# A change to a kernel

A Trainium2 kernel in raw Bass. Each change is traced through the code before it is run; then its result is given, and at the end why.

## The inputs

From the reference program:

~~~python
kernel_name = 'mk_flamingo_gated_d2_seqx_r2_9564f7'
~~~

The reference program's inputs, by name, type and shape:

~~~text
x: float32 [2, 1024, 512]
ctx_512: float32 [2, 2048, 256]
g_xattn: float32 [2]
g_ffn: float32 [2]
L0_xattn_Wk: float32 [512, 512]
L0_xattn_bk: float32 [512]
L0_xattn_Wq: float32 [512, 512]
L0_xattn_bq: float32 [512]
L0_xattn_Wv: float32 [512, 512]
L0_xattn_bv: float32 [512]
L0_xattn_Wck: float32 [256, 512]
L0_xattn_bck: float32 [512]
L0_xattn_Wcq: float32 [512, 512]
L0_xattn_bcq: float32 [512]
L0_xattn_Wcv: float32 [256, 512]
L0_xattn_bcv: float32 [512]
L0_xattn_Wp: float32 [512, 512]
L0_xattn_bp: float32 [512]
L0_ffn_Ws: float32 [512, 8]
L0_ffn_bs: float32 [8]
L0_ffn_W1: float32 [8, 512, 2048]
L0_ffn_b1: float32 [8, 2048]
L0_ffn_W2: float32 [8, 2048, 512]
L0_ffn_b2: float32 [8, 512]
L1_xattn_Wq: float32 [512, 512]
L1_xattn_bq: float32 [512]
L1_xattn_Wk: float32 [256, 512]
L1_xattn_bk: float32 [512]
L1_xattn_Wv: float32 [256, 512]
L1_xattn_bv: float32 [512]
L1_xattn_Wo: float32 [512, 512]
L1_xattn_bo: float32 [512]
L1_ffn_Wr: float32 [512, 8]
L1_ffn_W1: float32 [8, 512, 2048]
L1_ffn_b1: float32 [8, 2048]
L1_ffn_W2: float32 [8, 2048, 512]
L1_ffn_b2: float32 [8, 512]
~~~

## The kernel

This version passes the check below. Parts that the changes do not touch are left out, as marked.

~~~python
from contextlib import ExitStack
import concourse.bass as bass
import numpy as np
from concourse import mybir
F32 = mybir.dt.float32
F32R = mybir.dt.float32r
BF16 = mybir.dt.bfloat16
FP16 = mybir.dt.float16
I32 = mybir.dt.int32
ALU = mybir.AluOpType
ACT = mybir.ActivationFunctionType
AX = mybir.AxisListType
# ... lines 13 to 28 left out
class Phase:
# ... lines 30 to 34 left out
    def __exit__(self, *what):
        if self.sems and what[0] is None and self.name != "keep":
# ... lines 37 to 49 left out
def constants(nc, keep, g_xattn, g_ffn):
# ... lines 51 to 56 left out
    with Phase(nc, "const") as ph:
# ... lines 58 to 60 left out
        filled, made, loaded, done, ends = (ph.sem(x) for x in ("filled", "made", "loaded", "done", "ends"))
        with nc.Block() as block:
# ... lines 63 to 92 left out
            def _(act):
                act.wait_ge(loaded, 2 * DMA)
                act.activation(c["tanhg"][:, :], c["gates"][:, :], ACT.Tanh).then_inc(ends, 1)
                act.wait_ge(ends, 1)
    return c
def project(nc, name, c, src, tokens, width, norm, rows_out, cols_out):
# ... lines 99 to 101 left out
    RING = 4
# ... lines 103 to 131 left out
        before = [sum(stores[q] for q in range(k % RING, k, RING)) for k in range(units)]
# ... lines 133 to 321 left out
class Job:
# ... lines 323 to 341 left out
    def adds(self, step=None):
        below = [kb for kb in self.pooled if step is None or kb < step * STEP]
        return max(0, len(below) - 1)
class Plan:
    def __init__(self, units):
# ... lines 347 to 352 left out
        self.job_of = [j for j, job in enumerate(self.jobs) for _ in range(job.steps)]
        self.first_of = [min(j.first for j in self.jobs if j.u == u) for u in range(len(units))]
        self.last_of = [max(j.last for j in self.jobs if j.u == u) for u in range(len(units))]
        self.groups = [(j, g) for j, job in enumerate(self.jobs) for g in range(len(job.groups))]
# ... lines 357 to 380 left out
        at = {g: m for m, gs in self.groups_at.items() for g in gs}
        self.max_at = [at[self.groups_before[j + 1] - 1] for j in range(len(self.jobs))]
        self.turn_at = {m: [] for m in range(-1, n)}
        for j, job in enumerate(self.jobs):
            m = self.max_at[j]
            self.turn_at[m + 2 if m >= 0 and m + 2 < n else -1 if m < 0 else m].append(j)
            assert m < 0 or m + 2 < job.first
# ... lines 388 to 403 left out
    def ends(self, m):
        j = self.job_of[m]
        return j if self.jobs[j].last == m else None
def attention(nc, name, c, units):
    plan = Plan(units)
    jobs, N_STEPS, N_JOBS = plan.jobs, plan.steps, len(plan.jobs)
    KEYS = max(u.keys for u in units)
    RING, SC, DEEP, BUFS = 3, 3, 4, 2
    ROWS = GH * QB // P
    with Phase(nc, name) as ph:
        KS = [ph.sb(f"keys{b}", [P, GH, KEYS], F32R) for b in range(BUFS)]
        QS = [ph.sb(f"queries{b}", [P, GH, T], F32R) for b in range(BUFS)]
        VS = [ph.sb(f"values{b}", [P, KEYS // P, P]) for b in range(BUFS)]
        KN = [ph.sb(f"keysn{b}", [P, KEYS], F32R) for b in range(BUFS)]
        QN = [ph.sb(f"queriesn{b}", [P, T], F32R) for b in range(BUFS)]
# ... lines 419 to 423 left out
        both = [ph.sb(f"both{d}", [P, 2, QB]) for d in range(DEEP)]
# ... lines 425 to 432 left out
        (scored, exped, valued, max_ready, max_read, top_ready, job_done, drained, inverted, normed, added,
         ones_set) = (ph.sem(x) for x in ("scored", "exped", "valued", "max_ready", "max_read", "top_ready",
                                          "job_done", "drained", "inverted", "normed", "added", "ones_set"))
        flat_in = [ph.sem(f"flat_in{b}") for b in range(BUFS)]
        stack_in = [ph.sem(f"stack_in{b}") for b in range(BUFS)]
# ... lines 438 to 440 left out
        def load_flat(sp, u, piece):
            unit, b = units[u], u % BUFS
            if piece == 0:
                sp.dma_start(KN[b][:, 0:unit.keys].bitcast(F32), unit.k_src[unit.row, :, 0, :]).then_inc(flat_in[b], DMA)
            else:
                sp.dma_start(QN[b][:, :].bitcast(F32), unit.q_src[unit.row, :, 0, :]).then_inc(flat_in[b], DMA)
        def load_stack(sp, u, piece):
            unit, b = units[u], u % BUFS
            row, t = piece % 3, unit.keys // P // 4
            if piece < 3:
                half = (0, 1, 0)[row]
                sp.dma_start(KS[b][row * HD:(row + 1) * HD, :, 0:unit.keys].bitcast(F32),
                             unit.k_src[unit.row, :, half, :].rearrange("(h d) n -> d h n", d=HD)
                             ).then_inc(stack_in[b], DMA)
            elif piece < 6:
                half = (0, 0, 1)[row]
                sp.dma_start(QS[b][row * HD:(row + 1) * HD, :, :].bitcast(F32),
                             unit.q_src[unit.row, :, half, :].rearrange("(h d) n -> d h n", d=HD)
                             ).then_inc(stack_in[b], DMA)
            else:
                k0 = (piece - 6) * t
                sp.dma_start(VS[b][:, k0:k0 + t, :],
                             unit.v_src[unit.row, k0 * P:(k0 + t) * P, :].rearrange("(t p) f -> p t f", p=P)
                             ).then_inc(stack_in[b], DMA)
        with nc.Block() as block:
            @block.sync
            def _(sp):
                def set_row(j):
                    job = jobs[j]
                    sp.wait_ge(exped, plan.turn_item[j] + 1)
                    if job.u >= BUFS:
                        sp.wait_ge(valued, plan.last_of[job.u - BUFS] + 1)
                    q0 = job.qb * QB
                    for t in range(QB // P):
                        sp.dma_start(QS[job.u % BUFS][3 * HD:3 * HD + 1, :, q0 + t * P:q0 + (t + 1) * P].bitcast(F32),
                                     topT[t * GH:(t + 1) * GH, j % 2, :].bitcast(F32)
                                     ).then_inc(row_set[j % DEEP], DMA)
                def take_den(j):
                    d = j % DEEP
                    sp.wait_ge(drained, j + 1)
                    sp.dma_start(den[d][:, :], both[d][0:P:HD, 1, :]).then_inc(den_in[d], DMA)
                def put_inv(j):
                    d = j % DEEP
                    sp.wait_ge(inverted, j + 1)
                    sp.dma_start(rows[d].rearrange("h (r q) -> (h r) q", r=HD), inv[d][:, :]).then_inc(inv_out[d], DMA)
                def take_over(j):
                    d = j % DEEP
                    sp.wait_ge(inv_out[d], DMA * (j // DEEP + 1))
                    for h in range(GH):
                        sp.dma_start(over[d][h * HD:(h + 1) * HD, :], rows[d][h, :].partition_broadcast(HD)
                                     ).then_inc(over_in[d], DMA)
                def store(j):
                    d, job = j % DEEP, jobs[j]
                    sp.wait_ge(normed, j + 1)
                    sp.dma_start(job.unit.y_dst[job.unit.row, :, job.qb * QB:(job.qb + 1) * QB], y[d][:, :]
                                 ).then_inc(y_out[d], DMA)
                for piece in range(FLAT):
                    load_flat(sp, 0, piece)
                for piece in range(STACK):
                    load_stack(sp, 0, piece)
                for piece in range(FLAT):
                    load_flat(sp, 1, piece)
                for j in plan.turn_at[-1]:
                    set_row(j)
                for piece in range(STACK):
                    load_stack(sp, 1, piece)
                for m in range(N_STEPS + 8):
                    for back, move in ((2, take_den), (3, put_inv), (4, take_over), (7, store)):
                        if 0 <= m - back < N_STEPS and plan.ends(m - back) is not None:
                            move(plan.ends(m - back))
                    for j in plan.turn_at.get(m, ()):
                        set_row(j)
                    for u in range(len(units) - BUFS):
                        piece = m - max(plan.unit_max_at[u], 0) - 1
                        if 0 <= piece < FLAT:
                            sp.wait_ge(max_ready, plan.unit_groups[u])
                            load_flat(sp, u + BUFS, piece)
                        for piece in range(2 * (m - plan.last_of[u] - 1), 2 * (m - plan.last_of[u])):
                            if 0 <= piece < STACK:
                                sp.wait_ge(valued, plan.last_of[u] + 1)
                                load_stack(sp, u + BUFS, piece)
                for d in range(DEEP):
                    sp.wait_ge(y_out[d], DMA * len(range(d, N_JOBS, DEEP)))
            @block.gpsimd
# ... lines 525 to 530 stand in the diff
                    if j >= DEEP:
                        pool.wait_ge(y_out[d], DMA * (j // DEEP))
                    pool.tensor_tensor(y[d][:, :], both[d][:, 0, :], over[d][:, :], ALU.mult).then_inc(normed, 1)
                for m in range(N_STEPS + 8):
                    if 0 <= m - 6 < N_STEPS and plan.ends(m - 6) is not None:
                        normalize(plan.ends(m - 6))
                    if m >= N_STEPS:
                        continue
                    j = plan.job_of[m]
                    job, s = jobs[j], m - jobs[j].first
                    here = [kb for kb in job.pooled if kb // STEP == s]
                    k = plan.adds(m)
                    ps = psums[:, j % 2, :, :]
                    for kb in here:
                        at = probs[:, m % RING, kb % STEP, :, :]
                        if kb == job.pooled[0]:
                            continue
                        pool.wait_ge(exped, plan.item[m, 2 * (kb % STEP) + 1] + 1)
                        if kb == job.pooled[1]:
                            if j >= 2:
                                pool.wait_ge(job_done, j - 1)
                            pool.tensor_tensor(ps, probs[:, m % RING, 0, :, :], at, ALU.add).then_inc(added, 1)
                        else:
                            pool.wait_ge(added, k)
                            pool.tensor_tensor(ps, ps, at, ALU.add).then_inc(added, 1)
                        k += 1
            @block.tensor
            def _(pe):
                def maxima(k):
                    j, g = plan.groups[k]
                    job, (t, part, cols, masked) = jobs[j], jobs[j].groups[g]
                    b = job.u % BUFS
                    if job.qb == 0 and g == 0:
                        pe.wait_ge(flat_in[b], FLAT * DMA * (job.u // BUFS + 1))
                    if k:
                        pe.wait_ge(max_read, k)
                    q0 = (job.qb * (QB // P) + t) * P
                    for h in range(GH):
                        rows_h = slice(h * HD, (h + 1) * HD)
                        mm = pe.matmul(mx[:, h, 0:cols], QN[b][rows_h, q0:q0 + P],
                                       KN[b][rows_h, part * BLK:part * BLK + cols], start=True, stop=True)
                    if masked:
                        for h in range(GH):
                            mm = pe.matmul(mx[:, h, cols - P:cols], c["identr"][:, :], c["maskq"][:, :],
                                           start=False, stop=True, skip_group_check=True)
                    mm.then_inc(max_ready, 1)
                def turn(j):
                    item = plan.turn_item[j]
                    pe.wait_ge(top_ready, j + 1)
                    if item >= SC:
                        pe.wait_ge(exped, item - SC + 1)
                    pe.transpose(sc[0:ROWS, item % SC, 0:P], top[:, j % 2, :], c["ident"][:, :]).then_inc(scored, 1)
                def scores(m, i):
                    j, item = plan.job_of[m], plan.item[m, i]
                    job = jobs[j]
# ... lines 586 to 591 stand in the diff
                        pe.wait_ge(exped, item - SC + 1)
                    kb, n0, masked = job.blocks[(m - job.first) * STEP + i // 2]
                    for half in range(2):
                        h = 2 * (i % 2) + half
                        out = sc[:, item % SC, half * QB:(half + 1) * QB]
                        mm = pe.matmul(out[:, n0:], KS[b][0:3 * HD + 1, h, kb * P:(kb + 1) * P],
                                       QS[b][0:3 * HD + 1, h, job.qb * QB + n0:(job.qb + 1) * QB], start=True, stop=True)
                        if masked:
                            mm = pe.matmul(out[:, n0:n0 + P], c["identr"][:, :], c["maskk"][:, :],
                                           start=False, stop=True, skip_group_check=True)
                    mm.then_inc(scored, 1)
                def values(m, i):
                    j = plan.job_of[m]
                    job = jobs[j]
                    b = job.u % BUFS
                    pe.wait_ge(exped, plan.item[m, 2 * i + 1] + 1)
                    if m == job.first and i == 0 and j:
                        pe.wait_ge(drained, j)
                    kb, n0, _ = job.blocks[(m - job.first) * STEP + i]
                    for h in range(GH):
                        mm = pe.matmul(acc[h * HD:(h + 1) * HD, 0, n0:], VS[b][:, kb, h * HD:(h + 1) * HD],
                                       probs[:, m % RING, i, h, n0:], start=kb == 0,
                                       stop=kb == len(job.blocks) - 1, skip_group_check=True)
                    if kb not in job.pooled:
                        for h in range(GH):
                            mm = pe.matmul(acc[h * HD:(h + 1) * HD, 1, n0:], c["onesf"][:, 0:HD],
                                           probs[:, m % RING, i, h, n0:], start=False, stop=False,
                                           skip_group_check=True)
                    if i < STEP - 1:
                        return
                    mm.then_inc(valued, 1)
                    if m == job.last:
                        if job.pooled:
                            pe.wait_ge(added, plan.adds(m + 1))
                            for h in range(GH):
                                mm = pe.matmul(acc[h * HD:(h + 1) * HD, 1, :], c["onesf"][:, 0:HD],
                                               psums[:, j % 2, h, :], start=False, stop=True, skip_group_check=True)
                            mm.then_inc(job_done, 1)
# ... lines 630 to 636 stand in the diff
                    turn(j)
                for m in range(N_STEPS + 1):
                    if m < N_STEPS:
                        scores(m, 0)
                        scores(m, 1)
                        for k in plan.groups_at[m]:
                            maxima(k)
                    if m:
                        values(m - 1, 0)
                    if m < N_STEPS:
                        scores(m, 2)
                        for j in plan.turn_at[m]:
                            turn(j)
                        scores(m, 3)
                    if m:
                        values(m - 1, 1)
            @block.scalar
            def _(act):
                def turned(j):
                    item = plan.turn_item[j]
                    act.wait_ge(scored, item + 1)
                    if j >= 2:
                        act.wait_ge(row_set[(j - 2) % DEEP], ROW * DMA * ((j - 2) // DEEP + 1))
                    act.activation(topT[:, j % 2, :], sc[0:ROWS, item % SC, 0:P], ACT.Copy, scale=-1.0
                                   ).then_inc(exped, 1)
                def exponent(m, i):
                    job, item = jobs[plan.job_of[m]], plan.item[m, i]
                    _, n0, _ = job.blocks[(m - job.first) * STEP + i // 2]
                    if m >= RING and i == 0:
                        act.wait_ge(valued, m - RING + 1)
                        if plan.adds(m - RING + 1):
                            act.wait_ge(added, plan.adds(m - RING + 1))
                    act.wait_ge(scored, item + 1)
                    heads = slice(2 * (i % 2), 2 * (i % 2) + 2)
                    act.activation(probs[:, m % RING, i // 2, heads, n0:],
                                   sc[:, item % SC, :].rearrange("p (h q) -> p h q", q=QB)[:, :, n0:],
                                   ACT.Exp, scale=SCALE).then_inc(exped, 1)
                def drain(j):
                    d = j % DEEP
                    act.wait_ge(job_done, j + 1)
                    if j >= DEEP:
                        act.wait_ge(normed, j - DEEP + 1)
                    act.activation(both[d][:, :, :], acc[:, :, :], ACT.Copy).then_inc(drained, 1)
                for j in plan.turn_at[-1]:
                    turned(j)
                for m in range(N_STEPS + 1):
# ... lines 683 to 694 stand in the diff
                    j, g = plan.groups[k]
                    t, part, cols, _ = jobs[j].groups[g]
                    dve.wait_ge(max_ready, k + 1)
                    dve.tensor_reduce(parts[j % DEEP][:, :, t, part], mx[:, :, 0:cols], AX.X, ALU.max
                                      ).then_inc(max_read, 1)
                    if g == len(jobs[j].groups) - 1:
                        dve.wait_ge(max_read, k + 1)
                        if j >= 2:
                            dve.wait_ge(exped, plan.turn_item[j - 2] + 1)
                        dve.tensor_reduce(top[:, j % 2, :].rearrange("p (t h) -> p h t", h=GH),
                                          parts[j % DEEP][:, :, :, 0:jobs[j].parts], AX.X, ALU.max
                                          ).then_inc(top_ready, 1)
                def invert(j):
                    d = j % DEEP
                    dve.wait_ge(den_in[d], DMA * (j // DEEP + 1))
                    if j >= DEEP:
                        dve.wait_ge(inv_out[d], DMA * (j // DEEP))
                    dve.reciprocal(inv[d][:, :], den[d][:, :]).then_inc(inverted, 1)
                for k in plan.groups_at[-1]:
                    reduce(k)
                for m in range(N_STEPS + 3):
                    if m < N_STEPS:
                        for k in plan.groups_at[m]:
                            reduce(k)
                    if 0 <= m - 2 < N_STEPS and plan.ends(m - 2) is not None:
                        invert(plan.ends(m - 2))
def out_stage(nc, name, c, yT, w_out, b_out, gate, res, dst, xn_dst, w_router, b_router, logits):
    C, NT, J = D // P, BLK // P, T // BLK
    with Phase(nc, name) as ph:
        wo = ph.sb("wo", [P, C, D])
        bo = ph.sb("bo", [P, D])
        wr = ph.sb("wr", [P, C, E])
        br = ph.sb("br", [P, E])
        yin = [ph.sb(f"yin{n}", [P, C, BLK]) for n in range(len(yT))]
        yt = ph.sb("yt", [P, C, BLK]) if len(yT) > 1 else yin[0]
        y_ready = ph.sem("y_ready")
        xres = ph.sb("xres", [P, NT, D])
        xnew = ph.sb("xnew", [P, NT, D])
        tmp = ph.sb("tmp", [P, NT, D])
        xn = ph.sb("xn", [P, NT, D])
        xT = ph.sb("xT", [P, C, BLK])
        stats = ph.sb("stats", [P, NT, 6])
        mv = ph.sb("mv", [P, NT, 2])
        std = ph.sb("std", [P, NT])
        rstd = ph.sb("rstd", [P, NT])
        bank = [ph.ps(f"bank{n}") for n in range(4)]
        turn = [ph.ps(f"turn{n}") for n in range(2)]
        lg = ph.ps("lg", (P, NT, E))
        (weights, y_in, res_in, used, product, sum_ready, stats_ready, var_ready, std_ready, rstd_ready, xn_ready,
         turned, xT_ready, routed, copied, x_stored, xn_stored, cleared) = (
            ph.sem(x) for x in ("weights", "y_in", "res_in", "used", "product", "sum_ready", "stats_ready",
                                "var_ready", "std_ready", "rstd_ready", "xn_ready", "turned", "xT_ready", "routed",
                                "copied", "x_stored", "xn_stored", "cleared"))
        banks_read = ph.sem("banks_read")
        n_weights = 4 if b_router is not None else 3
        BLOCKS = B * J
        with nc.Block() as block:
            @block.sync
            def _(sp):
                sp.dma_start(wo[:, :, :], w_out.rearrange("(c p) n -> p c n", p=P)).then_inc(weights, DMA)
                sp.dma_start(bo[:, :], b_out.partition_broadcast(P)).then_inc(weights, DMA)
                sp.dma_start(wr[:, :, :], w_router.rearrange("(c p) n -> p c n", p=P)).then_inc(weights, DMA)
                if b_router is not None:
                    sp.dma_start(br[:, :], b_router.partition_broadcast(P)).then_inc(weights, DMA)
                def rows(tensor, i):
                    return tensor[i * BLK:(i + 1) * BLK, :].rearrange("(t p) d -> p t d", p=P)
                for i in range(BLOCKS + 1):
                    if i < BLOCKS:
                        if i > 0:
                            if len(yT) > 1:
                                sp.wait_ge(y_ready, i)
                            else:
                                sp.wait_ge(product, i * NT)
                        for tile, y in zip(yin, yT):
                            sp.dma_start(tile[:, :, :], y[i // J * NG:(i // J + 1) * NG, :,
                                                          i % J * BLK:(i % J + 1) * BLK]
                                         .rearrange("g p n -> p g n")).then_inc(y_in, DMA)
                        if i > 0:
                            sp.wait_ge(sum_ready, i)
                        sp.dma_start(xres[:, :, :], rows(res, i)).then_inc(res_in, DMA)
# ... lines 775 to 822 left out
            def _(dve):
                dve.sem_inc(xT_ready, 2)
                dve.sem_inc(copied, 1)
                if b_router is None:
# ... lines 827 to 1034 left out
def experts(nc, name, c, xn, acc, index, weight, k, w1, b1, w2, b2, gelu):
# ... lines 1036 to 1040 left out
    RING, GF = 4, 2 * BLK // k
    AHEAD = RING - 1
    TURNS = {HALF + 1: range(0, C // 2), HALF + 2: range(C // 2, C)}
    with Phase(nc, name) as ph:
# ... lines 1045 to 1079 left out
        with nc.Block() as block:
# ... lines 1081 to 1172 left out
            def _(act):
# ... lines 1174 to 1191 left out
                def body(e, last):
                    for m in range(CHUNKS):
# ... lines 1194 to 1196 left out
                        if split[0] is not None:
# ... lines 1198 to 1211 left out
            def _(dve):
# ... lines 1213 to 1230 left out
                def body(e, last):
                    for m in range(CHUNKS):
# ... lines 1233 to 1235 left out
                        if split[0] is not None:
# ... lines 1237 to 1331 left out
~~~

## The check

Each version is built for the chip and then run in the instruction-level simulator with its race detector on. The run must end, and the outputs must be finite and agree with the reference within bounds. A version can fail by a data race, a semaphore race, a deadlock, NaN or inf, wrong values, a read of memory that it has not written, or a refusal by the build. The simulator fills memory that was never written with NaN and refuses most reads of bytes that still belong to an earlier tile.

## Change 1, to the kernel above

~~~diff
--- before.py
+++ after.py
@@ -525,6 +525,7 @@
             def _(pool):
                 for b in range(BUFS):
                     pool.memset(KS[b][3 * HD:3 * HD + 1, :, :].bitcast(F32), 1.0).then_inc(ones_set, 1)
+                pool.wait_ge(ones_set, BUFS)
                 def normalize(j):
                     d = j % DEEP
                     pool.wait_ge(over_in[d], GH * DMA * (j // DEEP + 1))
@@ -586,6 +587,7 @@
                     b = job.u % BUFS
                     if m == job.first and i == 0:
                         if job.qb == 0:
+                            pe.wait_ge(ones_set, min(job.u + 1, BUFS))
                             pe.wait_ge(stack_in[b], STACK * DMA * (job.u // BUFS + 1))
                         pe.wait_ge(row_set[j % DEEP], ROW * DMA * (j // DEEP + 1))
                     if item >= SC:
@@ -630,7 +632,6 @@
                         else:
                             pe.wait_ge(valued, m + 1)
                             pe.sem_inc(job_done, 1)
-                pe.wait_ge(ones_set, BUFS)
                 for k in plan.groups_at[-1]:
                     maxima(k)
                 for j in plan.turn_at[-1]:
@@ -683,12 +684,12 @@
                     if m < N_STEPS:
                         for i in range(3):
                             exponent(m, i)
-                    if m and plan.ends(m - 1) is not None:
-                        drain(plan.ends(m - 1))
                     if m < N_STEPS:
                         for j in plan.turn_at[m]:
                             turned(j)
                         exponent(m, 3)
+                    if m and plan.ends(m - 1) is not None:
+                        drain(plan.ends(m - 1))
             @block.vector
             def _(dve):
                 def reduce(k):
~~~

### Trace

1. The hunks in order.
 - Pool: `pool.wait_ge(ones_set, BUFS)` is added after the two memsets of KS row `3 * HD`.
 - PE `scores`: `pe.wait_ge(ones_set, min(job.u + 1, BUFS))` is added at a unit's first job.
 - PE top level: `pe.wait_ge(ones_set, BUFS)` before the early maxima is removed.
 - ACT: `drain` (acc to `both[d]`, `drained`) moves behind `turned` and `exponent(m, 3)`.

2. Pool wait. Before it stand two memsets, b=0 and b=1, each with `.then_inc(ones_set, 1)`. BUFS is 2, so the count reaches 2 from Pool alone. Nothing the memsets need lies behind the wait, and it cannot hang.

3. Who reads KS row `3 * HD`? Only `scores`, through `KS[b][0:3 * HD + 1, ...]`. The first scores of unit 0 now wait for 1, those of unit 1 for min(2,2)=2, and those of unit 2 and later for 2. Later jobs of a unit follow on the same PE queue. Loads write rows `row * HD:(row + 1) * HD` with row up to 2, so they stop before row `3 * HD` and never overwrite the ones. Reuse of a buffer by unit 2 therefore needs no new memset.

4. Can the count 1 come from the wrong memset? Only Pool increments `ones_set`. The Trainium skill calls GpSimd's queue strict FIFO, but warns that its cores are not held together between instructions. Both memsets touch the same single partition, hence the same owning core, and completion counts only when all eight cores report. That core does b=0 before b=1, so b=1 cannot complete before b=0's bytes are written. Count 1 thus means KS[0] row is there. Unit 1 reads KS[1] only at count 2.

5. What did the removed wait protect? `maxima` reads QN, KN, `identr` and `maskq`; its data wait is `flat_in[b]`, and mx reuse is held by `max_read`. `turn` reads `top` after `top_ready`, and for sc reuse waits `exped`. Neither reads KS. The only memset target is KS, so these early instructions lose no needed order.

6. Moved drain, hang question. PE step m issues scores(m,0), scores(m,1), maxima, values(m-1,0), scores(m,2), turns, scores(m,3), values(m-1,1). A job ending at m-1 raises `job_done` in the last of these. ACT step m is now exponents 0..2, turned, exponent 3, drain. Exponent 3 needs `scored` from scores(m,3), issued before the values that raise `job_done`. scores(m,3) needs the item three back exped, which is earlier on ACT. No circle arises; the new order matches PE's own order.

7. The next reader: `pe.wait_ge(drained, j)` stands in values(m,0), in PE step m+1. Before it, scores(m+1,0) and (m+1,1) need exped items at least three back, at most in ACT step m, ahead of the drain. With one-step jobs, values(m-1,0) in PE step m needs the drain from ACT step m-1, which ends before step m's turned or exponent(m,3). That also holds.

8. `turned(j)` waits `row_set[(j - 2) % DEEP]`. Could SP be stuck on the delayed drain? SP `take_den` for a job ended at m-1 comes at SP step m+1. `set_row` calls for turns up to step m are issued by SP step m. Those waiting at step m need drains only from ACT step m-1 or earlier. The row DMA that turned needs is issued in time.

9. Pool. Drain waits `normed, j - DEEP + 1`. With one-step jobs, j-4 ends at L and j at L+4, so drain(j) is in ACT step L+5 while normalize(j-4) is in Pool step L+6. Pool step L+5 may wait `exped` of (L+5,3). That exponent now precedes the drain, so no circle arises even then. PE's final pooled wait on `added` for step m-1 needs at most exped (m-1,3), done in ACT step m-1, and normalizations of jobs ended at m-7 or before.

10. Races from running turned and exponent 3 before drain. Exponent 3 writes probs slot m%3; `valued, m - RING + 1` and the `added` wait at i==0 cover readers of step m-3. PE's final denominator matmuls read `psums`, not probs. topT is covered by `row_set`. acc remains held: values of the next job wait `drained`, and drain waits `job_done`. `both[d]` reuse is still behind `normed`. exped numbering is unchanged, since drain increments only `drained`.

11. Weighing: no fault was found. The riskiest access is unit 0's KS[0] ones row, closed by `pe.wait_ge(ones_set, min(job.u + 1, BUFS))` with memsets in order b=0, b=1. Lines of Phase cleanup are left out, but Pool and PE both reach the full count. The forecast is a pass.

Verdict before the run: it passes the check (chance of passing: 92 in 100).

### Result

The version passed the check. It also gave the right result on a Trainium2 chip.

## Why change 1 passed

A near version failed with a data race:

~~~text
RaceCondition: Serialization hazard (Pool instruction with Q7 core 0 writing SBUF partitions 96-111 then Pool instruction with Q7 core 6 writing SBUF partitions 96-111): the earlier instruction is Pool instruction #27 and engine Pool is only synchronized with Pool instructions through #26 when the current instruction issues; two Q7 cores both reading, or both writing, the same 16 SBUF partitions at the same time can corrupt data and hang the Pool engine (seen on trn2 hardware). Make the Pool engine wait for the earlier instruction's completion before it issues the current one.
Earlier instruction:
[cut]
~~~

From that version to this one:

~~~diff
--- before.py
+++ after.py
@@ -526,4 +526,5 @@
                 for b in range(BUFS):
                     pool.memset(KS[b][3 * HD:3 * HD + 1, :, :].bitcast(F32), 1.0).then_inc(ones_set, 1)
+                pool.wait_ge(ones_set, BUFS)
                 def normalize(j):
                     d = j % DEEP
~~~

The place most likely to break is Pool's own queue. `KS[b][3 * HD:3 * HD + 1, :, :]` starts at partition 96, and Q7 cores are counted from the operand's start, so core 0 writes there. A later `pool.tensor_tensor` on full tiles starts at 0, so core 6 handles partitions 96-111. The message states the rule: two cores both writing (or both reading) the same 16 partitions at once can corrupt data and hang Pool. A skill page adds that consecutive Pool instructions are no barrier between cores.

Before the change, PE waited for `ones_set` to reach `BUFS` (2) before any work, and Pool's first add waits on `exped`, which depends on PE. That carried both memsets' completion to Pool. The change removes this wait, and unit 0's scores need only `min(job.u + 1, BUFS)` = 1. Without the Pool wait, `exped` proves just the first memset. This fits the message: Pool is synchronized through #26, while #27 is unfinished. #27 is likely the b=1 memset and the later instruction likely the first add into `psums`; the printed message names neither. `pool.wait_ge(ones_set, BUFS)` makes Pool wait for both memsets before any add or normalize.

The trace in hindsight. The forecast was right, but its reasons missed the deciding risk. Step 2 saw that the Pool wait cannot hang and never asked what it orders. Step 5 examined only what the early PE instructions read and left out the order that the removed PE wait gave Pool through `exped`. Step 11 is false in "The riskiest access is unit 0's KS[0] ones row": the riskiest pair is the memset of KS[1] against Pool's first full-partition `tensor_tensor`, closed by the Pool wait. Steps 3 and 4 do close the PE reads of the ones rows, at counts 1 and 2. The pass also settles, for this test's shapes, the hang questions about the later `drain` in steps 6 to 9.

To carry over. When a completion wait on another engine is weakened or removed, check whether it also ordered Pool against its own earlier instructions, especially when a Pool operand starts at a partition other than 0 and later ones start at 0.
